# A change to a kernel

A Trainium2 kernel in raw Bass. Each change is traced through the code before it is run; then its result is given, and at the end why.

## The inputs

From the reference program:

~~~python
kernel_name = 'mk_vit_tower_d2_tok_img768_r4_1c9512'
~~~

The reference program's inputs, by name, type and shape:

~~~text
x: float32 [16, 3, 96, 96]
L0_tok_W_proj: float32 [192, 768]
L0_tok_b_proj: float32 [192]
L0_attn_gamma: float32 [192]
L0_attn_beta: float32 [192]
L0_attn_w_qkv: float32 [192, 2304]
L0_attn_w_out: float32 [768, 192]
L0_attn_b_out: float32 [192]
L0_ffn_w_in: float32 [1024, 192]
L0_ffn_g_in: float32 [192]
L0_ffn_w_out: float32 [192, 512]
L0_ffn_g_out: float32 [512]
L1_attn_qkv_weight: float32 [576, 192]
L1_attn_q_bias: float32 [192]
L1_attn_v_bias: float32 [192]
L1_attn_proj_weight: float32 [192, 192]
L1_attn_proj_bias: float32 [192]
L1_attn_ttt_lr_weight: float32 [12, 1, 192]
L1_attn_ttt_lr_bias: float32 [12, 1]
L1_attn_ttt_norm_weight: float32 [12, 16]
L1_attn_ttt_norm_bias: float32 [12, 16]
L1_attn_W1: float32 [12, 16, 16]
L1_attn_b1: float32 [12, 1, 16]
L1_ffn_gate_w: float32 [8, 192]
L1_ffn_w13: float32 [8, 1024, 192]
L1_ffn_w2: float32 [8, 192, 512]
L1_ffn_norm_w: float32 [8, 192]
~~~

## The kernel

This version passes the check below. Parts that the changes do not touch are left out, as marked.

~~~python
import math
from contextlib import ExitStack
import numpy as np
import concourse.bass as bass
from concourse import mybir
F32, F16, U32 = mybir.dt.float32, mybir.dt.float16, mybir.dt.uint32
ALU, ACT, AX = mybir.AluOpType, mybir.ActivationFunctionType, mybir.AxisListType
B, NP, D = 16, 36, 192
T = B * NP
CPP = 768
KC = CPP // 128
NT = -(-T // 128)
HF = D // 2
DT = D - 128
XW = 128 + 2 * DT
AH, AD = 12, 64
HP = AH // 2
PAIRS = B // 2
FH = 512
TH, TD = 12, 16
G3 = 3
TT = -(-B // G3)
TR = G3 * NP
# ... lines 24 to 29 left out
QCOLS = ((0, T // 2 + 64 - NP), (T // 2 + 64 - NP, T))
PARTS = ((0, 0), (0, 1), (1, 0))
# ... lines 32 to 38 stand in the diff
             "d": "down", "m": "wmean"}
WV_AT = 2 * AH * AD
TABLES = ("tri", "iota", "iota8", "slot", "tid", "bmask", "hsel", "bd")
ROWS = {}
# ... lines 43 to 45 left out
    ROWS[_name] = (_at, _n)
# ... lines 47 to 50 left out
def tower(nc, d, out):
    ctx = ExitStack()
    with ctx:
        def sb(name, shape, dt=F32):
            return ctx.enter_context(nc.sbuf_tensor(name, shape, dt))
        def sem(name):
            return ctx.enter_context(nc.semaphore(name))
# ... lines 58 to 61 left out
        V_W, K_W, WQKV_W = B * HP * 128, HP * B * 72, 2 * 3 * AH * AD
        arenaV = sb("arena_v", [128, V_W])
        arenaK = sb("arena_k", [128, K_W + WQKV_W])
# ... lines 65 to 80 left out
        def carve(at, *dims, rows=128, dt=F32):
            n = int(np.prod(dims))
            w = n if dt == F32 else (n + 1) // 2
            assert at[0] + w <= A2W, (at, w)
            v = arena[0:rows, at[0]:at[0] + w]
            at[0] += w
            if dt != F32:
                v = v.bitcast(dt)
            if len(dims) == 2:
                v = v.rearrange("p (a b) -> p a b", a=dims[0])
            if len(dims) == 3:
                v = v.rearrange("p (a b c) -> p a b c", a=dims[0], b=dims[1])
            if len(dims) == 4:
                v = v.rearrange("p (a b c e) -> p a b c e", a=dims[0], b=dims[1], c=dims[2])
            return v
        at = [0]
# ... lines 97 to 105 left out
        at = [KC * T]
        y = carve(at, 3, FH)
        sg = carve(at, 4, FH)
        junk = carve(at, FH)
# ... lines 110 to 132 stand in the diff
        oh = carve(at, NT, CAP, dt=F16)
        ohT = carve(at, len(LATE), 2, T, rows=SH, dt=F16)
        posb = carve(at, T, rows=SH, dt=F16)
        zp2 = [carve(at, 3, CAP, dt=F16) for _ in range(2)]
# ... lines 137 to 153 left out
        tok16 = carve(at, 2, NT, E, dt=F16)
        tok_at, sum_at = carve(at, 2, E, rows=SH).bitcast(U32), carve(at, 2, E, rows=SH).bitcast(U32)
        empty = carve(at, 2, E, rows=SH)
# ... lines 157 to 164 stand in the diff
            return rows[0:r, o:o + n]
        cols = sb("cols", [HF, 10])
        nw = sb("nw", [128, 2, E])
        idf, idh = sb("idf", [128, 128]), sb("idh", [128, 128], F16)
# ... lines 169 to 174 left out
        bmask = sb("bmask", [TR, G3])
        hsel = sb("hsel", [HF, 2, TH])
        bd = sb("bd", [HF + 1, HF])
        stage_a, stage2 = sb("stage_a", [128, 4 * FH]), sb("stage2", [128, 4, D])
        wide = arena[:, KC * T:KC * T + 4 * FH]
        ohc = stage_a[:, 0:NT * CAP].bitcast(F16).rearrange("p (x i n) -> p x i n", x=2, i=NT)
# ... lines 181 to 187 stand in the diff
        wpj = sb("wpj", [HF, 2, D])
        gateT = sb("gateT", [HF, 2, E])
# ... lines 190 to 193 left out
        am2, c2, ssq = sb("am2", [128, NT]), sb("c2", [128, NT]), sb("ssq", [128, NT])
        wsum, mw, sw, mwd = sb("wsum", [128, 2]), sb("mw", [128, 2]), sb("sw", [128, 2]), sb("mwd", [128, 2])
# ... lines 196 to 202 stand in the diff
        cws, cwx = sb("cws", [SH, 2, E]), sb("cwx", [SH, 2, 2 * E])
# ... lines 204 to 206 left out
        free = [sem(f"bank{i}_evacuated") for i in range(8)]
        full = [sem(f"bank{i}_filled") for i in range(8)]
        dve_s, act_s, pool_s = sem("dve_step"), sem("act_step"), sem("pool_step")
        ln_arg, ln_pow, ln_x = sem("ln_arg"), sem("ln_pow"), sem("ln_x")
        ld = {}
        def loaded(name):
            name = "tables" if name in TABLES else name
            if name not in ld:
                ld[name] = sem(f"loaded_{name}")
            return ld[name]
        zeroed = sem("zeroed")
        v_stored, vbd_loaded = sem("v_stored"), [sem(f"v_of_pair{p}_loaded") for p in range(PAIRS)]
        exped, rinved, normed, hbias = sem("exped"), sem("rinved"), sem("normed"), sem("hbias")
        rows_made = sem("ttt_rows_made")
        x_round, yg_done, sq_done, arg2, pow2, y_scale, c1_done, yi_done = (sem(n) for n in (
            "xi_rounded", "y_times_g", "ysq_done", "y_arg", "y_pow", "y_scale", "c1_done", "yi_quantised"))
# ... lines 223 to 228 stand in the diff
            "patch_hi", "patch_lo", "wv_hi", "wv_lo", "wqk_high_negated", "wo_high_negated"))
        wk_lo, wq_lo, wo_lo = (sem(n) for n in ("wk_low_added", "wq_low_added", "wo_low_added"))
        xn_hi, xn_lo, q_hi, k_hi, v_hi, p_hi, p_lo, ao_hi = (sem(n) for n in (
            "xn_hi", "xn_lo", "q_hi", "k_hi", "v_hi", "p_hi", "p_lo", "ao_hi"))
        tt_sq, tt_var, tt_sqrt, tt_sig, tt_g = (sem(n) for n in (
            "ttt_square", "ttt_var", "ttt_sqrt", "ttt_sigmoid", "ttt_grad"))
        tw_hi, tw_lo, x1_hi = (sem(n) for n in ("ttt_weight_hi", "ttt_weight_lo", "ttt_x_hi"))
        z_squared, e_done, o_done = (sem(n) for n in ("ttt_z_squared", "ttt_rstd_spread", "ttt_out"))
        mk_done, lam, ex1, cw_done, xs_f, xs_hi, xs_done = (sem(n) for n in (
            "mask_done", "logit_gap", "gap_exp", "cw_done", "xs_scaled", "xs_hi", "xs_lo"))
        oh_done, oht_done, z_hi, act_hi, act_lo, yp_done = (sem(n) for n in (
            "onehot", "onehotT", "z_hi", "act_hi", "act_lo", "y_split"))
        cleared, placed, x_stored, picked, tok_done, tok_rows, sw_done, y_scaled = (sem(n) for n in (
            "scratch_cleared", "zero_made", "x_rows_stored", "choices_onehot", "tokens_marked", "token_rows",
            "slot_weights", "y_weighted"))
        summed = [sem(f"rows_added_to_sum{k}") for k in range(2)]
        sum_loaded = [sem(f"sum{k}_loaded") for k in range(2)]
        zr_loaded = [sem(f"rows_of_expert{e}_loaded") for e in range(E)]
        fin, stored = sem("output_ready"), sem("output_stored")
        use, count = {}, [0] * 8
        ring = [0, list(range(8))]
        def plan(*key, at=None):
            if at is None:
                at = ring[1][ring[0] % len(ring[1])]
                ring[0] += 1
            use[key] = (at, count[at])
            count[at] += 1
        for i in range(NT):
            plan("embed", i)
        for i in range(NT):
            plan("xnT", i)
        for i in range(NT):
            for c in range(2):
# ... lines 262 to 269 stand in the diff
        IDLE = ring[1][ring[0] % 8]
        idle_from = count[IDLE]
        ring = [0, [(IDLE + 1 + b) % 8 for b in range(7)]]
        planned(BANKS_OF_FFN)
# ... lines 274 to 280 stand in the diff
                for j in range(2):
                    for m in range(2):
                        plan("Q", j, m)
# ... lines 284 to 323 left out
        def claim(eng, *key):
            b, n = use[key]
            if n:
                eng.wait_ge(free[b], n)
            return bank[b]
        def wait_full(eng, *key):
            b, n = use[key]
            eng.wait_ge(full[b], n + 1)
            return bank[b]
        def wait_evac(eng, *key):
            b, n = use[key]
            eng.wait_ge(free[b], n + 1)
        def fills(ins, *key):
            ins.then_inc(full[use[key][0]], 1)
        def frees(ins, *key):
            ins.then_inc(free[use[key][0]], 1)
        class Steps:
            def __init__(self, eng, s):
                self.eng, self.s, self.n = eng, s, 0
            def do(self, ins):
                ins.then_inc(self.s, 1)
                self.n += 1
            def settle(self):
                if self.n:
                    self.eng.wait_ge(self.s, self.n)
            def then(self, ins):
                self.do(ins)
                self.settle()
# ... lines 352 to 360 left out
        def negate_high(act, e):
            act.wait_ge(expert_loaded[e], 32)
            nc.scalar.activation(w13p[e][:, 1], w13p[e][:, 0], ACT.Copy, scale=-1.0).then_inc(negated, 1)
            nc.scalar.activation(w2p[e][:, 1], w2p[e][:, 0], ACT.Copy, scale=-1.0).then_inc(negated, 1)
# ... lines 365 to 370 left out
        def _(sp):
            def load(dst, name, src=None):
                sp.dma_start(dst, d[name] if src is None else src).then_inc(loaded(name), 16)
            for k in range(KC):
                sp.dma_start(xraw[:, k, :], d["xT"][:, k, :]).then_inc(loaded(f"x{k}"), 16)
                sp.dma_start(wpraw[:, k, :], d["wpT"][:, k, :]).then_inc(loaded(f"x{k}"), 16)
# ... lines 377 to 382 left out
            sp.wait_ge(loaded("wk"), 16)
            sp.wait_ge(loaded("wq"), 16)
            load(rows[:, 0:o], "rows", d["rows"][0:o].partition_broadcast(128))
            load(rows[:, o + n:], "rows", d["rows"][o + n:].partition_broadcast(128))
            load(stage13, "w_in")
# ... lines 388 to 398 stand in the diff
                wait_evac(sp, "v", i, 1)
                sp.dma_start(v_scr[128 * i:128 * i + r, :], v_sb[0:r, i].rearrange("p h c x -> p (h c x)")).then_inc(v_stored, 16)
            sp.wait_ge(v_stored, 16 * NT)
            sp.wait_ge(zeroed, 2)
# ... lines 403 to 409 left out
            for k in range(2):
                sp.dma_start(y_sum[k].rearrange("(i p) d -> p i d", p=128),
                             zero[:, 0:D].unsqueeze(1).broadcast_to([128, NT + 1, D])).then_inc(cleared, 16)
# ... lines 413 to 429 left out
        def _(pe):
            mm, tr = nc.tensor.matmul, nc.tensor.transpose
# ... lines 432 to 449 left out
            pe.wait_ge(loaded("idh"), 16)
            def x_transposed(key, ln, tiles=range(NT)):
                pe.wait_ge(loaded("idf"), 16)
# ... lines 453 to 476 left out
            def weight_sums():
                bk = claim(pe, "wmean")
                pe.wait_ge(wq_part, 2)
                pe.wait_ge(zeroed, 1)
# ... lines 481 to 483 left out
            def keys_queries(hp, n):
                for key, o, (c0, c1) in (("k", AH * AD, KCOLS[n]), ("q", 0, QCOLS[n])):
                    bk = claim(pe, key, hp, n)
                    pe.wait_ge(wk_lo if key == "k" else wq_lo, 16)
# ... lines 488 to 515 left out
            def values(p):
# ... lines 517 to 525 left out
                fills(ins, "PV", p)
            def transposed(p, c):
                bk = claim(pe, "PT", p, c)
                pe.wait_ge((p_hi, p_lo)[c], p + 1)
# ... lines 530 to 544 stand in the diff
                keys_queries(hp, 1)
            scores(0)
            scores(1)
            keys_queries(5, 1)
# ... lines 549 to 559 stand in the diff
            transposed(2, 1)
            scores(6)
# ... lines 562 to 587 left out
            pe.wait_ge(loaded("tri"), 16)
# ... lines 589 to 653 left out
            pe.wait_ge(tw_lo, 2)
            pe.wait_ge(zeroed, 3)
# ... lines 656 to 667 stand in the diff
            for jo in range(2):
                for n in range(2):
                    bk = claim(pe, "Q", jo, n)
                    for m, (a_, w_) in enumerate(PARTS):
# ... lines 672 to 676 left out
            pe.wait_ge(loaded("tables"), 16 * len(TABLES))
            pe.wait_ge(zeroed, 4)
            def weight_gradient(t):
                pe.wait_ge(tt_g, t // 3 + 1)
                wait_evac(pe, "A", t)
# ... lines 682 to 687 left out
            def new_state(u):
                if u == 0:
                    pe.wait_ge(bdw1_done, 3)
# ... lines 691 to 727 left out
            pe.wait_ge(loaded("wpj"), 16)
# ... lines 729 to 744 left out
            pe.wait_ge(loaded("gateT"), 16)
# ... lines 746 to 755 left out
            pe.wait_ge(loaded("tables"), 16 * len(TABLES))
# ... lines 757 to 874 left out
        def _(dve):
            st_ = Steps(dve, dve_s)
            v = nc.vector
            def stats(i, A, c, second=None):
# ... lines 879 to 883 left out
                v.tensor_scalar(arg[0:r, i:i + 1], mv[0:r, i, 1:2], A, c, ALU.mult, ALU.add).then_inc(ln_arg, 1)
# ... lines 885 to 891 left out
            for k in range(KC):
                dve.wait_ge(x_hi, 2 * k + 2)
                v.tensor_tensor(xpT[:, 1, k, :], xraw[:, k, :], xpT[:, 0, k, :], ALU.subtract).then_inc(x_lo, 1)
                v.tensor_tensor(wp16[:, 1, k, :], wpraw[:, k, :], wp16[:, 0, k, :], ALU.subtract).then_inc(x_lo, 1)
            dve.wait_ge(loaded("row_proj"), 16)
# ... lines 897 to 899 left out
                frees(v.tensor_tensor(h[0:r, i, :], bk[0:r, 0:D], row("b_proj", r), ALU.add), "embed", i)
# ... lines 901 to 906 left out
            v.tensor_tensor(wqkv[:, 1, :, 1536:], wqkvraw[:, :, 1536:], wqkv[:, 0, :, 1536:], ALU.subtract).then_inc(wv_lo, 1)
            for i in range(NT):
                r = rows_of(i)
                dve.wait_ge(xn_hi, i + 1)
                v.tensor_tensor(x16[:, 1, :, 128 * i:128 * i + r], xnT[:, :, 128 * i:128 * i + r],
                                x16[:, 0, :, 128 * i:128 * i + r], ALU.subtract).then_inc(xn_lo, 1)
# ... lines 913 to 919 left out
            def kq_low(hp, n):
                bk = wait_full(dve, "k", hp, n)
                dve.wait_ge(k_hi, HP * n + hp + 1)
# ... lines 923 to 929 left out
                dve.wait_ge(q_hi, HP * n + hp + 1)
# ... lines 931 to 933 left out
            def state_sums():
                dve.wait_ge(loaded("rows"), 32)
                dve.wait_ge(loaded("w1s"), 16)
                dve.wait_ge(loaded("bd"), 16 * len(TABLES))
# ... lines 938 to 941 left out
                st_.do(v.tensor_tensor(b1c[:].rearrange("p (a b) -> p a b", b=TD), row("b1", TR).rearrange("p (a b) -> p a b", b=TD),
                                       b1m[:].unsqueeze(2).broadcast_to([TR, TH, TD]), ALU.subtract))
                st_.then(v.tensor_tensor(w1s[:, :, :], w1s[:, :, :], wmean[:, :].unsqueeze(2).broadcast_to([HF, 2, TD]), ALU.subtract))
            def state_weights():
                for j in range(2):
# ... lines 947 to 953 stand in the diff
                bk = wait_full(dve, "wo", i)
                dve.wait_ge(hbias, 1)
                frees(v.tensor_tensor(h[0:r, i, :], bk[0:r, 0:D], h[0:r, i, :], ALU.add), "wo", i)
# ... lines 957 to 964 left out
            def weight_means():
# ... lines 966 to 972 left out
                dve.sem_inc(w_scaled, 1)
# ... lines 974 to 979 left out
            def softmax_low(p):
# ... lines 981 to 983 left out
                v.tensor_tensor(P16[:, p % 2, 1, :], P[:, p % 3, :], P16[:, p % 2, 0, :], ALU.subtract).then_inc(p_lo, 1)
# ... lines 985 to 1044 left out
            dve.wait_ge(zeroed, 1)
# ... lines 1046 to 1060 left out
            softmax_low(1)
# ... lines 1062 to 1068 stand in the diff
            softmax_differences(5)
            softmax_sums(4)
# ... lines 1071 to 1107 left out
            y_scales(0)
            gated(3)
# ... lines 1110 to 1116 stand in the diff
            y_scales(3)
            y_largest(4)
# ... lines 1119 to 1131 left out
            def heads(ap, n):
                return ap[:, n * NH3:(n + 1) * NH3]
            def flat(x, n):
                return x[:, 3 * n:3 * n + 3, :].rearrange("p t (h c) -> p (t h) c", c=TD)
            def bc(ap):
                return ap.unsqueeze(2).broadcast_to([TR, NH3, TD])
# ... lines 1138 to 1144 stand in the diff
                st_.then(v.tensor_reduce(a, flat(SQ, n), AX.X, ALU.add))
                v.tensor_scalar(a, a, 1.0 / TD, 1e-6, ALU.mult, ALU.add).then_inc(tt_var, 1)
            def head_rstd(n, k):
                a, b_, c_ = heads(hv[0], n), heads(hv[1], n), heads(hv[2], n)
# ... lines 1149 to 1154 left out
            def w_step(t):
                for j in range(2):
# ... lines 1157 to 1159 left out
                    ins = v.tensor_tensor(Wt[:, t % 2, j, :].rearrange("p (g n) -> p g n", g=G3),
                                          bk[0:HF + 1, 0:G3 * HF].rearrange("p (g n) -> p g n", g=G3),
                                          bd[:, :].unsqueeze(1).broadcast_to([HF + 1, G3, HF]), ALU.mult)
                    frees(ins, "gW", t, j)
# ... lines 1164 to 1191 stand in the diff
            def rstd_spread(n):
                head_rstd(n, 2 + n + 1)
                rb = heads(hv[1], n).rearrange("p (t h) -> p t h", h=TH).unsqueeze(3).broadcast_to([TR, 3, TH, TD])
                v.tensor_copy(E32[:, 3 * n:3 * n + 3, :].rearrange("p t (h c) -> p t h c", c=TD), rb).then_inc(e_done, 1)
# ... lines 1196 to 1211 left out
                ins.then_inc(o_done, 1)
            dve.wait_ge(rows_made, 1)
# ... lines 1214 to 1220 stand in the diff
            gradient(1)
# ... lines 1222 to 1240 left out
            for i in range(NT):
                r = rows_of(i)
                v.tensor_scalar(xs[0:r, i, :], h[0:r, i, :], mv[0:r, i, 0:1], rs[0:r, NT + i:NT + i + 1],
                                ALU.subtract, ALU.mult).then_inc(xs_f, 1)
            bk = wait_full(dve, "logits")
            dve.wait_ge(zeroed, 5)
# ... lines 1247 to 1255 left out
            v.tensor_tensor(wts[:, :, 0], top[:, :, 1], top[:, :, 0], ALU.subtract).then_inc(lam, 1)
            st_.settle()
            st_.then(v.tensor_copy(topf[:], topi[:]))
            dve.wait_ge(loaded("tables"), 16 * len(TABLES))
# ... lines 1260 to 1265 left out
            def x_low(tiles):
                for i in tiles:
                    r = rows_of(i)
                    dve.wait_ge(xs_hi, i + 1)
                    v.tensor_tensor(xsp[0:r, 1, i, 0:D], xs[0:r, i, :], xsp[0:r, 0, i, 0:D], ALU.subtract).then_inc(xs_done, 1)
# ... lines 1271 to 1279 left out
            dve.wait_ge(loaded("tables"), 16 * len(TABLES))
# ... lines 1281 to 1311 left out
            def activated_low(e):
# ... lines 1313 to 1315 left out
                v.tensor_tensor(actp2[e % 2][:, 1], actf[:, :, :], actp2[e % 2][:, 0], ALU.subtract).then_inc(act_lo, 1)
            def routing_weights():
# ... lines 1318 to 1326 left out
                v.tensor_tensor(wx16[:, :, :, E:], wm[:], wx16[:, :, :, 0:E], ALU.subtract).then_inc(cw_done, 1)
# ... lines 1328 to 1353 left out
            def y_weighed(e):
# ... lines 1355 to 1366 left out
                v.tensor_tensor(yp2[n][:, 1], yf[:, :, :], yp2[n][:, 0], ALU.subtract).then_inc(yp_done, 1)
# ... lines 1368 to 1408 left out
        def _(act):
# ... lines 1410 to 1414 left out
            for k in range(KC):
                act.wait_ge(loaded(f"x{k}"), 32)
                a(xpT[:, 0, k, :], xraw[:, k, :], ACT.Copy).then_inc(x_hi, 1)
                a(wp16[:, 0, k, :], wpraw[:, k, :], ACT.Copy).then_inc(x_hi, 1)
            act.wait_ge(loaded("cols"), 16)
            act.wait_ge(loaded("wv"), 16)
            a(wqkv[:, 0, :, 1536:], wqkvraw[:, :, 1536:], ACT.Copy).then_inc(wv_hi, 1)
            for i in range(NT):
                r = rows_of(i)
                if i == 2:
                    act.wait_ge(loaded("wk"), 16)
                    a(wqkv[:, 1, :, 768:1536], wqkv[:, 0, :, 768:1536], ACT.Copy, scale=-1.0).then_inc(wqk_negated, 1)
                bk = wait_full(act, "xnT", i)
# ... lines 1428 to 1431 left out
                wait_evac(act, "xnT", i)
                a(x16[:, 0, :, 128 * i:128 * i + r], xnT[:, :, 128 * i:128 * i + r], ACT.Copy).then_inc(xn_hi, 1)
            act.wait_ge(loaded("wq"), 16)
            a(wqkv[:, 1, :, 0:768], wqkv[:, 0, :, 0:768], ACT.Copy, scale=-1.0).then_inc(wqk_negated, 1)
            for i in range(NT):
                r = rows_of(i)
                for c in range(2):
                    bk = wait_full(act, "v", i, c)
                    a(v_sb[0:r, i, 6 * c:6 * c + 6, :, 0], bk[0:r, 0:384].rearrange("p (h c) -> p h c", h=6),
                      ACT.Copy).then_inc(v_hi, 1)
            def kq_high(hp, n):
# ... lines 1443 to 1450 left out
                a(qT[:, 0, hp, c0:c1], bk[:, 0:c1 - c0], ACT.Copy, scale=AD ** -0.5).then_inc(q_hi, 1)
            def weight_summed(w, n):
                act.wait_ge(loaded("w_in"), 16)
                act.wait_ge(loaded("w_out2"), 16)
# ... lines 1455 to 1457 left out
            def read_high(p):
                bk = wait_full(act, "PV", p)
                a(aoT[:, 0, :, 72 * p:72 * p + 72], bk[:, 0:432].rearrange("p (h q) -> p h q", h=HP),
                  ACT.Copy).then_inc(ao_hi, 1)
            def softmax_high(p):
# ... lines 1463 to 1465 left out
                a(P16[:, p % 2, 0, :], P[:, p % 3, :], ACT.Copy).then_inc(p_hi, 1)
# ... lines 1467 to 1474 left out
            act.wait_ge(zeroed, 1)
# ... lines 1476 to 1479 left out
            act.wait_ge(loaded("woT"), 16)
            a(woT[:, 1], woT[:, 0], ACT.Copy, scale=-1.0).then_inc(wo_negated, 1)
# ... lines 1482 to 1491 left out
            exponential(3)
# ... lines 1493 to 1498 stand in the diff
            transposes_copied(2, 1)
# ... lines 1500 to 1513 left out
            act.wait_ge(loaded("wa"), 16)
            wait_full(act, "S", PAIRS - 1)
            a(wa16[:, 0], wa[:, :, :], ACT.Copy).then_inc(tw_hi, 1)
# ... lines 1517 to 1524 left out
            transposes_copied(7, 0)
# ... lines 1526 to 1534 stand in the diff
            read_high(7)
# ... lines 1536 to 1596 left out
            for i in range(NT):
                r = rows_of(i)
                bk = wait_full(act, "x1T", i)
                a(xnp[:, 0, :, 128 * i:128 * i + r], bk[0:HF, 0:256].rearrange("p (j n) -> p j n", j=2)[:, :, 0:r],
                  ACT.Copy).then_inc(x1_hi, 1)
            negate_high(act, 0)
            def k_masked(t):
                bk = wait_full(act, "A", t)
                for b in range(G3):
                    ins = a(Km[:, G3 * t + b, :, 0:HF], bk[0:TR, 0:D].rearrange("p (j n) -> p j n", j=2), ACT.Copy,
                            scale=bmask[:, b:b + 1])
                frees(ins, "A", t)
# ... lines 1609 to 1616 stand in the diff
                if u >= 3:
                    wait_full(act, "var", 0)
                a(sqf[:, u % 3], z, ACT.Square).then_inc(z_squared, 1)
                frees(a(zT[:, u], z, ACT.Copy), "Z", u)
            def roots(k):
# ... lines 1622 to 1625 left out
                    wait_evac(act, "var", n)
                a(hv[1][:, n * 36:n * 36 + 36], hv[0][:, n * 36:n * 36 + 36], ACT.Sqrt).then_inc(tt_sqrt, 1)
# ... lines 1628 to 1633 stand in the diff
            for t in range(1, 3):
                k_masked(t)
            table(ACT.Sqrt)
            for j in range(2):
                for n in range(2):
                    bk = wait_full(act, "Q", j, n)
# ... lines 1640 to 1647 stand in the diff
            for u in range(3):
                z_out(u)
# ... lines 1650 to 1666 left out
            for i in range(NT):
                r = rows_of(i)
                act.wait_ge(xs_f, i + 1)
                a(xsp[0:r, 0, i, 0:D], xs[0:r, i, :], ACT.Copy).then_inc(xs_hi, 1)
# ... lines 1671 to 1677 left out
            def z_high(e):
# ... lines 1679 to 1682 left out
                a(zp2[e % 2][:, 2, :], bk[:, CAP:2 * CAP], ACT.Copy, scale=nw[:, 1, e:e + 1]).then_inc(z_hi, 1)
# ... lines 1684 to 1696 left out
            def activated_high(e):
# ... lines 1698 to 1701 left out
                a(actp2[e % 2][:, 0], actf[:, :, :], ACT.Copy).then_inc(act_hi, 1)
            def y_scaled_copy(e):
                act.wait_ge(sw_done, 1)
                bk = wait_full(act, "y", e)
                a(ys[:, e, 0:D], bk[0:SH, 0:D], ACT.Copy, scale=cws[:, 0, e:e + 1]).then_inc(y_scaled, 1)
# ... lines 1707 to 1720 left out
        def _(pool):
# ... lines 1722 to 1729 left out
            st_.do(g.memset(pmagic[:], MAGIC))
            st_.do(g.memset(am[:], 0.0))
# ... lines 1732 to 1737 stand in the diff
                g.dma_start(wqkv[:, 0, :, c:c + AH * AD], d["wqkv"][:, :, c:c + AH * AD]).then_inc(loaded(name), 16)
# ... lines 1739 to 1742 left out
            def weight_low(n, w, w16):
                pool.wait_ge(tw_hi, n + 1)
                g.tensor_tensor(w16[:, 1], w[:, :, :], w16[:, 0], ALU.subtract).then_inc(tw_lo, 1)
# ... lines 1746 to 1753 left out
            g.memset(arenaV[0:72, :], 0.0).then_inc(zeroed, 1)
            g.dma_start(woT[:, 0], d["woT"]).then_inc(loaded("woT"), 16)
            pool.wait_ge(ln_x, NT)
            pool.wait_ge(loaded("rows"), 32)
# ... lines 1758 to 1763 left out
            st_.settle()
# ... lines 1765 to 1777 stand in the diff
                pool.wait_ge(rinved, p + 1)
                pv = P[:, p % 3, :].rearrange("p (h k) -> p h k", k=NP)
                g.tensor_tensor(pv, pv, ri[:, p % 2, :].unsqueeze(2).broadcast_to([128, AH, NP]), ALU.mult).then_inc(normed, 1)
# ... lines 1781 to 1790 left out
            def y_weighed_by_norm(i):
                r = rows_of(i)
                wait_evac(pool, "up", i)
                g.tensor_tensor(sg[0:r, i % 4, :], y[0:r, i % 3, :], row("g_out", r), ALU.mult).then_inc(yg_done, 1)
# ... lines 1795 to 1799 left out
            y_weighed_by_norm(4)
# ... lines 1801 to 1807 stand in the diff
                ins = g.tensor_tensor(h[0:r, i, :], h[0:r, i, :], row("pb", r), ALU.add)
# ... lines 1809 to 1812 left out
            pool.wait_ge(loaded("tables"), 16 * len(TABLES))
# ... lines 1814 to 1817 left out
            g.memset(q32[HF:HF + 1, :, :], 1.0).then_inc(zeroed, 1)
# ... lines 1819 to 1823 left out
            for i in range(NT):
# ... lines 1825 to 1828 left out
                if i == 1:
                    wait_full(pool, "proj", NT - 1)
                    st_.then(g.memset(lg[:], 0.0))
                    g.memset(posf[:], 0.0).then_inc(zeroed, 1)
# ... lines 1833 to 1862 left out
def laid_out(x):
# ... lines 1864 to 1869 left out
    rows = [x["L1_attn_v_bias"], x["L0_tok_b_proj"], x["L1_attn_ttt_lr_bias"].reshape(-1), x["L0_attn_b_out"], x["L0_ffn_g_in"],
# ... lines 1871 to 1885 left out
        "wa": tiles(qkv[0:2 * D].T, HF),
        "wvT": tiles(qkv[2 * D:].T, HF),
        "wkn": tiles(qkv[D:2 * D], HF),
        "lrT": tiles(x["L1_attn_ttt_lr_weight"].reshape(TH, D).T, HF),
# ... lines 1890 to 1918 left out
~~~

## The check

Each version is built for the chip and then run in the instruction-level simulator with its race detector on. The run must end, and the outputs must be finite and agree with the reference within bounds. A version can fail by a data race, a semaphore race, a deadlock, NaN or inf, wrong values, a read of memory that it has not written, or a refusal by the build. The simulator fills memory that was never written with NaN and refuses most reads of bytes that still belong to an earlier tile. The race detector takes semaphore waits and drains, with what follows from them, as order. Queue order serves between TensorE's matmuls and transposes, except in the row-tile case below; on another engine it does not order a compute instruction's write after an earlier compute instruction's read, whatever the distance. It also counts as data races, when nothing orders them, two engines on one PSUM bank and 32-partition quadrant, reads included; two matmuls from different row tiles of one tiling mode into one bank and quadrant; and two Pool instructions in which different Q7 cores both read or both write the same 16 partitions, the cores being counted from each operand's start partition. A wait on an engine's compute instruction covers its earlier compute instructions. Most reads of SBUF or PSUM bytes last written under another tensor's name are refused, padding included.

## Change 1, to the kernel above

~~~diff
--- before.py
+++ after.py
@@ -32,7 +32,7 @@
 MAGIC = 12582912.0
 BANKS_OF_ATTENTION = (
     "k00 q00 k10 q10 k20 q20 k30 q30 k40 q40 k50 q50 k01 q01 k11 q11 k21 q21 k31 q31 k41 q41 S0 S1 k51 q51 S2 S3 "
-    "T00 wz S4 T01 T10 T11 S5 V0 T20 T21 S6 V1 T30 V2 T31 T40 S7 V3 T41 T50 o0 V4 T51 o1 T60 V5 T61 T70 T71 V6 m o2 V7").split()
+    "T00 wz S4 T01 T10 T11 wy S5 V0 T20 T21 S6 V1 T30 V2 T31 T40 S7 V3 T41 T50 o0 V4 T51 o1 T60 V5 T61 T70 T71 V6 m o2 V7").split()
 BANKS_OF_FFN = (
     "o3 x0 o4 g0 u0 x1 x2 g1 u1 g2 u2 x3 x4 g3 u3 g4 u4 y0 d0 y1 y2 y3 d1 d2 y4 d3 d4").split()
 BANK_KEYS = {"k": "k", "q": "q", "S": "S", "T": "PT", "V": "PV", "o": "wo", "x": "xiT", "g": "gate", "u": "up", "y": "yiT",
@@ -110,23 +110,24 @@
         yiT = carve(at, 2, 4, 128, dt=F16)
         xiT = carve(at, 2, T, rows=HF, dt=F16)
         at = [0]
-        CZ = carve(at, TT, 2 * D + TH, rows=TR)
-        XH = carve(at, TT, D, rows=TR)
+        CZ = carve(at, TT, 2 * D, rows=TR)
+        YL = carve(at, TT, D + TH, rows=TR)
         GG = carve(at, TT, D, rows=TR)
         SQ = carve(at, TT, D, rows=TR)
-        E32 = XH
         zT = CZ[0:HF, :, 0:2 * TR].rearrange("p t (j n) -> p t j n", j=2)
         Km = carve(at, TT * G3, 2, HF + 1, rows=TR)
         q32 = carve(at, 2, TT * TR, rows=HF + 1)
         Wt = carve(at, 2, 2, G3 * HF, rows=HF + 1)
         sqf = carve(at, G3, 2, TR, rows=HF)
+        E32 = carve(at, TT, D, rows=TR)
         o_w7 = 3 * (EW13 + EW2)
         def weight_parts(n, rows=HF):
             nonlocal o_w7
             v = arenaK[0:rows, o_w7:o_w7 + 2 * n].bitcast(F16).rearrange("p (x j n) -> p x j n", x=2, j=2)
             o_w7 += 2 * n
             return v
-        wa16, wb16 = weight_parts(2 * D), weight_parts(2 * D + TH)
+        wa16, wb16 = weight_parts(2 * D), weight_parts(3 * D + TH, rows=HF + 1)
+        yw = arenaK[0:HF + 1, o_w7:o_w7 + 2 * D].rearrange("p (j n) -> p j n", j=2)
         at = [0]
         xs = carve(at, NT, D)
         xsp = carve(at, 2, NT, XW, dt=F16)
@@ -157,8 +158,10 @@
         wts = carve(at, NT, 4)
         h = sb("h", [128, NT, D])
         xc = sb("xc", [128, NT, D])
-        xnT = sb("xnT", [HF, 2, TT * TR])
-        xnp = xnT[:, :, :].rearrange("p j n -> p (j n)").bitcast(F16).rearrange("p (x j n) -> p x j n", x=2, j=2)
+        xnT1 = sb("xnT", [HF + 1, 2, TT * TR])
+        xnT = xnT1[0:HF, :, :]
+        xnp1 = xnT1[:, :, :].rearrange("p j n -> p (j n)").bitcast(F16).rearrange("p (x j n) -> p x j n", x=2, j=2)
+        xnp = xnp1[0:HF]
         rows = sb("rows", [128, NROW])
         def row(name, r=128):
             o, n = ROWS[name]
@@ -181,7 +184,7 @@
         stage13 = stage_a[0:HF, :].rearrange("p (j n) -> p j n", j=2)
         wiq, w2q = sb("wiq", [HF, 2, 2 * FH], F16), sb("w2q", [128, 4, D], F16)
         wa = sb("wa", [HF, 2, 2 * D])
-        wb = sb("wb", [HF, 2, 2 * D + TH])
+        wb = sb("wb", [HF + 1, 2, 2 * D + TH])
         wkn = sb("wkn", [HF, 2, D])
         w1s = sb("w1s", [HF, 2, TD])
         bdw1 = sb("bdw1", [HF + 1, 2, HF])
@@ -196,7 +199,8 @@
         tail = 4 * (EW13 + EW2)
         hv = [arenaV[0:TR, tail + TT * TH * n:tail + TT * TH * (n + 1)] for n in range(6)]
         sig = arenaV[0:TR, tail + TT * TH * 6:tail + TT * TH * 7].rearrange("p (t h) -> p t h", t=TT)
-        rowb = rows[0:TR, 0:2 * D + TH]
+        bdw2 = row("b_proj", HF + 1).rearrange("p (j n) -> p j n", j=2)
+        halves = row("vb", HF + 1).rearrange("p (h c) -> p h c", c=TD // 2)
         gam2, b1c = row("b_out", TR), row("b1", TR)
         wmean = sb("wmean", [HF, 2])
         b1m = sb("b1m", [TR, TH])
@@ -223,6 +227,7 @@
         wq_part, wq_sum, wq_done = sem("weight_sums"), sem("weights_clipped"), sem("weights_quantised")
         w_scaled, w_rounded = sem("weight_scales"), sem("weights_rounded")
         bdw1_done = sem("bdw1_done")
+        bdw2_done, bias_rows = sem("bdw2_done"), sem("bias_rows")
         expert_loaded = [sem(f"expert{e}_loaded") for e in range(E)]
         negated = sem("expert_hi_negated")
         x_hi, x_lo, wv_hi, wv_lo, wqk_negated, wo_negated = (sem(n) for n in (
@@ -262,8 +267,8 @@
                 plan("v", i, c)
         def planned(names):
             for n in names:
-                if n == "wz":
-                    plan("wz")
+                if n in ("wz", "wy"):
+                    plan(n)
                 else:
                     plan(BANK_KEYS[n[0]], *(int(c) for c in n[1:]))
         planned(BANKS_OF_ATTENTION)
@@ -274,7 +279,7 @@
         for i in range(NT):
             plan("x1T", i)
         for n in range(2):
-            for key in ("B", "A"):
+            for key in ("B", "Y", "A"):
                 for t in range(3 * n, 3 * n + 3):
                     plan(key, t)
             if n == 0:
@@ -388,11 +393,13 @@
             load(stage2[:], "w_out2")
             for name, t in [("tri", tri), ("iota", iota), ("iota8", iota8), ("slot", slot),
                             ("tid", tid),
-                            ("bmask", bmask), ("hsel", hsel), ("bd", bd), ("nw", nw), ("wvT", wb[:, :, D:2 * D]),
+                            ("bmask", bmask), ("hsel", hsel), ("bd", bd), ("nw", nw), ("wvT", wb[0:HF, :, D:2 * D]),
                             ("wkn", wkn), ("w1s", w1s), ("wpj", wpj), ("gateT", gateT)]:
                 load(t if name == "wvT" else t[:], name)
             load(wa[:], "wa")
-            load(wb[:, :, 2 * D:], "lrT")
+            load(wb[0:HF, :, 2 * D:], "lrT")
+            o, n = ROWS["lrb"]
+            load(wb[HF:HF + 1, 0, 2 * D:], "lrT", d["rows"][o:o + n].partition_broadcast(1))
             for i in range(NT):
                 r = rows_of(i)
                 wait_evac(sp, "v", i, 0)
@@ -530,15 +537,15 @@
                 for hp in range(HP):
                     ins = tr(bk[0:72, :].bitcast(F16)[:, 128 * hp:128 * hp + 128], P16[:, p % 2, c, 72 * hp:72 * hp + 72], idh[:])
                 fills(ins, "PT", p, c)
-            def state_kernels():
-                bk = claim(pe, "wz")
-                pe.wait_ge(bdw1_done, 2)
+            def state_kernels(key, kernels, ready, n):
+                bk = claim(pe, key)
+                pe.wait_ge(ready, n)
                 pe.wait_ge(loaded("wkn"), 16)
                 for c in range(2):
                     for j in range(2):
-                        ins = mm(bk[0:HF, D * c + HF * j:D * c + HF * j + HF], wkn[:, j, HF * c:HF * c + HF], bdw1[0:HF, j, :],
+                        ins = mm(bk[0:HF, D * c + HF * j:D * c + HF * j + HF], wkn[:, j, HF * c:HF * c + HF], kernels[0:HF, j, :],
                                  start=True, stop=True)
-                fills(ins, "wz")
+                fills(ins, key)
             for hp in range(HP):
                 keys_queries(hp, 0)
             for hp in range(5):
@@ -549,11 +556,12 @@
             scores(2)
             scores(3)
             transposed(0, 0)
-            state_kernels()
+            state_kernels("wz", bdw1, bdw1_done, 2)
             scores(4)
             transposed(0, 1)
             transposed(1, 0)
             transposed(1, 1)
+            state_kernels("wy", bdw2, bdw2_done, 1)
             scores(5)
             values(0)
             transposed(2, 0)
@@ -656,12 +664,12 @@
             for i in range(NT):
                 wait_evac(pe, "x1T", i)
             def ttt_linear(grp):
-                for key, w, o, n in (("B", wb16, 0, 2 * D + TH), ("A", wa16, D, D)):
+                for key, w, x, o, n in (("B", wb16, xnp1, 0, 2 * D), ("Y", wb16, xnp1, 2 * D, D + TH), ("A", wa16, xnp, D, D)):
                     for t in range(3 * grp, 3 * grp + 3):
                         bk = claim(pe, key, t)
                         for m, (a_, w_) in enumerate(PARTS):
                             for j in range(2):
-                                ins = mm(bk[0:TR, 0:n], xnp[:, a_, j, TR * t:TR * t + TR], w[:, w_, j, o:o + n],
+                                ins = mm(bk[0:TR, 0:n], x[:, a_, j, TR * t:TR * t + TR], w[:, w_, j, o:o + n],
                                          start=m + j == 0, stop=m == 2 and j == 1)
                         fills(ins, key, t)
             ttt_linear(0)
@@ -947,7 +955,7 @@
                     v.tensor_tensor(bdw1[0:HF, j, :].rearrange("p (a b) -> p a b", b=TD),
                                     w1s[:, j, :].unsqueeze(1).broadcast_to([HF, HF // TD, TD]),
                                     bd[0:HF, :].rearrange("p (a b) -> p a b", b=TD), ALU.mult).then_inc(bdw1_done, 1)
-                st_.do(v.tensor_copy(rowb[:, D:2 * D], b1c[:]))
+                v.tensor_copy(wb[HF:HF + 1, 0, D:2 * D], b1c[HF:HF + 1, :]).then_inc(bias_rows, 1)
                 v.tensor_copy(bdw1[HF:HF + 1, :, :].rearrange("p j n -> p (j n)"), b1c[HF:HF + 1, :]).then_inc(bdw1_done, 1)
             def residual(i):
                 r = rows_of(i)
@@ -1062,7 +1070,7 @@
             softmax_sums(2)
             bk = wait_full(dve, "wz")
             dve.wait_ge(rows_made, 1)
-            frees(v.tensor_copy(wb[:, :, D:2 * D], bk[0:HF, 0:2 * D].rearrange("p (c n) -> p c n", c=2)), "wz")
+            frees(v.tensor_copy(wb[0:HF, :, D:2 * D], bk[0:HF, 0:2 * D].rearrange("p (c n) -> p c n", c=2)), "wz")
             softmax_differences(4)
             softmax_sums(3)
             softmax_low(2)
@@ -1110,7 +1118,8 @@
             y_largest(2)
             y_scales(1)
             dve.wait_ge(tw_hi, 2)
-            v.tensor_tensor(wb16[:, 1], wb[:, :, :], wb16[:, 0], ALU.subtract).then_inc(tw_lo, 1)
+            v.tensor_tensor(wb16[:, 1, :, 0:2 * D + TH], wb[:, :, :], wb16[:, 0, :, 0:2 * D + TH], ALU.subtract)
+            v.tensor_tensor(wb16[:, 1, :, 2 * D + TH:], yw[:, :, :], wb16[:, 0, :, 2 * D + TH:], ALU.subtract).then_inc(tw_lo, 1)
             y_largest(3)
             gated(4)
             y_scales(2)
@@ -1138,7 +1147,7 @@
             def linear(n):
                 for t in range(3 * n, 3 * n + 3):
                     bk = wait_full(dve, "B", t)
-                    frees(v.tensor_tensor(CZ[:, t, :], bk[0:TR, 0:2 * D + TH], rowb[:, :], ALU.add), "B", t)
+                    frees(v.tensor_copy(CZ[:, t, :], bk[0:TR, 0:2 * D]), "B", t)
             def key_variance(n):
                 dve.wait_ge(tt_sq, n + 1)
                 a = heads(hv[0], n)
@@ -1164,28 +1173,27 @@
             def gradient(n):
                 head_rstd(n, n + 1)
                 r_ = heads(hv[1], n)
-                z = CZ[:, 3 * n:3 * n + 3, D:2 * D]
-                xh, gg, sq = flat(XH, n), flat(GG, n), flat(SQ, n)
-                st_.then(v.tensor_tensor(XH[:, 3 * n:3 * n + 3, :].rearrange("p t (h c) -> p t h c", c=TD),
-                                         z.rearrange("p t (h c) -> p t h c", c=TD),
-                                         r_.rearrange("p (t h) -> p t h", h=TH).unsqueeze(3).broadcast_to([TR, 3, TH, TD]), ALU.mult))
-                st_.then(v.tensor_tensor(GG[:, 3 * n:3 * n + 3, :], XH[:, 3 * n:3 * n + 3, :],
-                                         gam2[:, :].unsqueeze(1).broadcast_to([TR, 3, D]), ALU.mult))
-                st_.then(v.tensor_tensor(GG[:, 3 * n:3 * n + 3, :], GG[:, 3 * n:3 * n + 3, :], CZ[:, 3 * n:3 * n + 3, 0:D], ALU.add))
-                st_.do(v.tensor_tensor(sq, gg, xh, ALU.mult))
-                st_.do(v.tensor_reduce(heads(hv[3], n), gg, AX.X, ALU.add))
-                st_.settle()
-                st_.then(v.tensor_reduce(heads(hv[4], n), sq, AX.X, ALU.add))
-                st_.do(v.tensor_scalar(heads(hv[4], n), heads(hv[4], n), 1.0 / TD, None, ALU.mult))
-                st_.do(v.tensor_scalar(heads(hv[3], n), heads(hv[3], n), 1.0 / TD, None, ALU.mult))
-                st_.settle()
+                c = slice(3 * n, 3 * n + 3)
+                z, sq, gg = CZ[:, c, D:2 * D], SQ[:, c, :], GG[:, c, :]
+                def by_head(x):
+                    return x.rearrange("p t (h c) -> p t h c", c=TD)
+                def spread(x):
+                    return x.rearrange("p (t h) -> p t h", h=TH).unsqueeze(3).broadcast_to([TR, 3, TH, TD])
+                wait_evac(dve, "B", 3 * n + 2)
+                wait_evac(dve, "Y", 3 * n + 2)
+                st_.do(v.tensor_tensor(heads(hv[3], n), r_, r_, ALU.mult))
+                st_.then(v.tensor_tensor(by_head(gg), by_head(YL[:, c, TH:]), spread(r_), ALU.mult))
+                st_.then(v.tensor_tensor(gg, gg, CZ[:, c, 0:D], ALU.add))
+                st_.then(v.tensor_tensor(sq, gg, z, ALU.mult))
+                st_.then(v.tensor_reduce(heads(hv[4], n), flat(SQ, n), AX.X, ALU.add))
                 dve.wait_ge(tt_sig, n + 1)
                 st_.do(v.scalar_tensor_tensor(out=heads(hv[5], n), in0=r_, scalar=-1.0 / (TD * NP),
-                                              in1=sig[:, 3 * n:3 * n + 3, :].rearrange("p t h -> p (t h)"), op0=ALU.mult, op1=ALU.mult))
-                st_.then(v.tensor_tensor(sq, xh, bc(heads(hv[4], n)), ALU.mult))
+                                              in1=sig[:, c, :].rearrange("p t h -> p (t h)"), op0=ALU.mult, op1=ALU.mult))
+                st_.then(v.scalar_tensor_tensor(out=heads(hv[4], n), in0=heads(hv[4], n), scalar=1.0 / TD,
+                                                in1=heads(hv[3], n), op0=ALU.mult, op1=ALU.mult))
+                st_.then(v.tensor_tensor(by_head(sq), by_head(z), spread(heads(hv[4], n)), ALU.mult))
                 st_.then(v.tensor_tensor(gg, gg, sq, ALU.subtract))
-                st_.then(v.tensor_tensor(gg, gg, bc(heads(hv[3], n)), ALU.subtract))
-                v.tensor_tensor(gg, gg, bc(heads(hv[5], n)), ALU.mult).then_inc(tt_g, 1)
+                v.tensor_tensor(flat(GG, n), flat(GG, n), bc(heads(hv[5], n)), ALU.mult).then_inc(tt_g, 1)
             def state_variance(n):
                 bk = wait_full(dve, "var", n)
                 frees(v.tensor_scalar(heads(hv[0], n), bk[0:TR, 0:NH3], 1.0 / TD, 1e-6, ALU.mult, ALU.add), "var", n)
@@ -1214,7 +1222,6 @@
             linear(0)
             key_variance(0)
             gradient(0)
-            linear(1)
             key_variance(1)
             for t in range(3):
                 w_step(t)
@@ -1493,6 +1500,8 @@
             transposes_copied(0, 1)
             transposes_copied(1, 0)
             transposes_copied(1, 1)
+            bk = wait_full(act, "wy")
+            frees(a(yw[0:HF], bk[0:HF, 0:2 * D].rearrange("p (c n) -> p c n", c=2), ACT.Copy), "wy")
             softmax_high(2)
             exponential(4)
             transposes_copied(2, 0)
@@ -1526,9 +1535,12 @@
             transposes_copied(7, 1)
             read_high(6)
             wait_evac(act, "wz")
-            act.wait_ge(loaded("lrT"), 16)
+            wait_evac(act, "wy")
+            act.wait_ge(loaded("lrT"), 32)
             act.wait_ge(rows_made, 1)
-            a(wb16[:, 0], wb[:, :, :], ACT.Copy).then_inc(tw_hi, 1)
+            act.wait_ge(bias_rows, 2)
+            a(wb16[:, 0, :, 0:2 * D + TH], wb[:, :, :], ACT.Copy)
+            a(wb16[:, 0, :, 2 * D + TH:], yw[:, :, :], ACT.Copy).then_inc(tw_hi, 1)
             act.wait_ge(w_scaled, 1)
             a(stage13[:], stage13[:], ACT.Identity, scale=sw[0:HF, 0:1], bias=pmagic[0:HF, 0:1]).then_inc(w_rounded, 1)
             a(stage2[:], stage2[:], ACT.Identity, scale=sw[:, 1:2], bias=pmagic[:, 0:1]).then_inc(w_rounded, 1)
@@ -1609,8 +1621,13 @@
             def z_square(n):
                 wait_evac(act, "B", 3 * n + 2)
                 a(SQ[:, 3 * n:3 * n + 3, :], CZ[:, 3 * n:3 * n + 3, D:2 * D], ACT.Square).then_inc(tt_sq, 1)
+            def copied(key, to, t):
+                bk = wait_full(act, key, t)
+                n = to.shape[2]
+                frees(a(to[:, t, :], bk[0:TR, 0:n], ACT.Copy), key, t)
             def rates(n):
-                a(sig[:, 3 * n:3 * n + 3, :], CZ[:, 3 * n:3 * n + 3, 2 * D:], ACT.Sigmoid).then_inc(tt_sig, 1)
+                wait_evac(act, "Y", 3 * n + 2)
+                a(sig[:, 3 * n:3 * n + 3, :], YL[:, 3 * n:3 * n + 3, 0:TH], ACT.Sigmoid).then_inc(tt_sig, 1)
             def z_out(u):
                 bk = wait_full(act, "Z", u)
                 z = bk[0:HF, 0:2 * TR].rearrange("p (j n) -> p j n", j=2)
@@ -1628,6 +1645,8 @@
             table(ACT.Sqrt)
             act.wait_ge(loaded("tables"), 16 * len(TABLES))
             z_square(0)
+            for t in range(3):
+                copied("Y", YL, t)
             k_masked(0)
             roots(0)
             rates(0)
@@ -1640,8 +1659,12 @@
                     ins = a(q32[0:HF, j, 288 * n:288 * n + 288], bk[0:HF, 0:288], ACT.Identity, bias=cols[:, 8 + j:9 + j])
                     frees(ins, "Q", j, n)
             for t in range(3, 6):
+                copied("B", CZ, t)
+            z_square(1)
+            for t in range(3, 6):
+                copied("Y", YL, t)
+            for t in range(3, 6):
                 k_masked(t)
-            z_square(1)
             roots(1)
             rates(1)
             table(ACT.Sqrt)
@@ -1732,6 +1755,8 @@
             st_.do(g.memset(rs[:], 1.0))
             st_.do(g.memset(qT[:, :, :, T:], 0.0))
             st_.settle()
+            st_.then(g.memset(wb[HF:HF + 1, 1, :], 0.0))
+            st_.settle()
             g.memset(arenaK[:, 0:K_W], 0.0).then_inc(zeroed, 1)
             pool.wait_ge(loaded(f"x{KC - 1}"), 32)
             for name, c in (("wk", AH * AD), ("wq", 0)):
@@ -1765,13 +1790,37 @@
             pool.wait_ge(hbias, 1)
             for name in ("wvT", "wa", "tables"):
                 pool.wait_ge(loaded(name), 16 * len(TABLES) if name == "tables" else 16)
-            st_.do(g.tensor_tensor(rowb[:, 0:D], row("tb", TR), row("vb", TR), ALU.subtract))
+            o, n = ROWS["tb"]
+            o2, n2 = ROWS["vb"]
+            st_.then(g.tensor_tensor(wb[HF:HF + 1, 0, 0:D], rows[HF:HF + 1, o:o + n], rows[HF:HF + 1, o2:o2 + n2], ALU.subtract))
             st_.do(g.tensor_tensor(gam2[:], row("tg", TR), row("tg", TR), ALU.mult))
-            st_.then(g.tensor_tensor(wb[:, :, 0:D], wa[:, :, D:2 * D], wb[:, :, D:2 * D], ALU.subtract))
+            st_.then(g.tensor_tensor(wb[0:HF, :, 0:D], wa[:, :, D:2 * D], wb[0:HF, :, D:2 * D], ALU.subtract))
             for j in range(2):
-                st_.do(g.tensor_tensor(wb[:, j, 0:D], wb[:, j, 0:D], row("tg", HF), ALU.mult))
-            st_.then(g.tensor_tensor(rowb[:, 0:D], rowb[:, 0:D], row("tg", TR), ALU.mult))
+                st_.do(g.tensor_tensor(wb[:, j, 0:D], wb[:, j, 0:D], row("tg", HF + 1), ALU.mult))
+            st_.settle()
             pool.sem_inc(rows_made, 1)
+            def head_means(to, x):
+                half = (lambda v, a, b: v[:, :, :, a:b]) if len(x.shape) == 4 else (lambda v, a, b: v[:, :, a:b])
+                st_.then(g.tensor_tensor(to, half(x, 0, 8), half(x, 8, 16), ALU.add))
+                for c in (4, 2, 1):
+                    st_.then(g.tensor_tensor(half(to, 0, c), half(to, 0, c), half(to, c, 2 * c), ALU.add))
+                st_.then(g.tensor_scalar(half(to, 0, 1), half(to, 0, 1), 1.0 / TD, None, ALU.mult))
+            t_heads = wb[:, :, 0:D].rearrange("p j (h c) -> p j h c", c=TD)
+            head_means(halves.rearrange("p (j h) c -> p j h c", j=2), t_heads)
+            st_.do(g.tensor_tensor(t_heads, t_heads, halves.rearrange("p (j h) c -> p j h c", j=2)[:, :, :, 0:1].broadcast_to([HF + 1, 2, TH, TD]),
+                                   ALU.subtract))
+            pool.wait_ge(bdw1_done, 3)
+            y_heads = bdw2[:, :, :].rearrange("p j (h c) -> p (j h) c", c=TD)
+            st_.then(g.tensor_tensor(bdw2[:], bdw1[:], gam2[0:HF + 1, :].rearrange("p (j n) -> p j n", j=2), ALU.mult))
+            head_means(halves[:, 0:TH, :], y_heads)
+            st_.do(g.tensor_tensor(y_heads, y_heads, halves[:, 0:TH, 0:1].broadcast_to([HF + 1, TH, TD]), ALU.subtract))
+            st_.settle()
+            pool.sem_inc(bdw2_done, 1)
+            wait_full(pool, "q", HP - 1, 1)
+            st_.then(g.memset(yw[HF:HF + 1, 1, :], 0.0))
+            st_.do(g.tensor_copy(yw[HF:HF + 1, 0, :].rearrange("p (j n) -> p j n", j=2), bdw2[HF:HF + 1, :, :]))
+            st_.settle()
+            pool.sem_inc(bias_rows, 1)
             pool.wait_ge(wo_negated, 1)
             g.dma_start(woT[:, 1], d["woT"], accum_op=ALU.add).then_inc(wo_lo, 16)
             for p in range(PAIRS):
@@ -1801,7 +1850,11 @@
             power(arg2, 5, 4, NT, pow2)
             for i in range(NT):
                 power(ln_arg, 2 * NT + i + 1, i, 0, ln_pow)
-            g.memset(xnp[:, :, :, T:], 0.0).then_inc(zeroed, 1)
+            st_.settle()
+            st_.then(g.memset(xnp[:, :, :, T:], 0.0))
+            st_.then(g.memset(xnp1[HF:HF + 1, 0, :, :], 1.0))
+            st_.then(g.memset(xnp1[HF:HF + 1, 1, :, :], 0.0))
+            pool.sem_inc(zeroed, 1)
             pool.wait_ge(ln_x, 2 * NT)
             for i in range(NT):
                 r = rows_of(i)
~~~

### Trace

1. Hunks, in order.
- Bank plan: `wy` goes between `T11` and `S5`.
- Carve: CZ narrows to 384, YL (204) is new, XH goes, E32 gets its own space. wb16 widens to 588 columns and 97 rows. yw is new in arenaK.
- xnT and wb gain partition 96.
- rowb goes. bdw2 takes the `b_proj` row and halves takes `vb`.
- New semaphores are bdw2_done and bias_rows. The planner gets `wy` and six `Y` banks.
- SP: wvT and lrT go to rows 0:96, and a second lrT DMA goes to row 96.
- PE: `state_kernels` runs twice, and `ttt_linear` has keys B, Y, A.
- DVE: bias copy, wz copy, split wb16 low, plain `linear`, new `gradient`, and `linear(1)` removed.
- ACT: yw copy, split wb16 high, `copied`, reordered group 1.
- Pool: row-96 memsets, head means, bdw2, yw row, xnp row.

2. Space. In arenaK, o_w7 = 3·EW, where EW = EW13+EW2. wa16 takes 768 words, wb16 2·588 = 1176 and yw 384, so the end is 3·EW+2328. arenaK has 6912+4608 = 11520. arenaV must hold 4·EW+504 in 12288, so EW ≤ 2946 and the end is at most 11166. That fits. In arena, the new sum is 2304+1224+1152+1152+3492+1296+1152+648+1152 = 13572 words against 12420 before. A2W is in omitted lines, so this limit cannot be checked.

3. Does yw destroy live attention data? It starts at 3·EW+1944. If EW is at least 1656 it lies in the wqkv part; EW is left out. Pool writes row 96 after `wait_full(pool, "q", HP - 1, 1)`. ACT writes rows 0:96 after `wait_full(act, "wy")`, and PE issues wy after q51. Matmuls complete in program order by the Trainium skill's TensorE page, so wqkv reads have ended. Nothing printed contradicts the placement.

4. Who writes all of wb before ACT reads it? Rows 0:96 come from Pool (0:192), DVE (192:384, from wz) and DMA (384:396). Row 96, j=1 is `g.memset(wb[HF:HF+1, 1, :], 0.0)`. Row 96, j=0 is Pool 0:192, DVE b1c at 192:384 and the lrb DMA at 384:396. ACT waits wz, wy, lrT 32 (two DMAs of 16), rows_made and bias_rows 2. The centring of 0:D comes after rows_made, but Pool's bias_rows increment follows it and a settle. yw row 96 also precedes that increment. DVE's wz copy touches D:2D only. Closed by `act.wait_ge(bias_rows, 2)`.

5. The high and low parts: ACT's first wb16 copy has no increment, but the second does on the same engine, and that wait covers the first. The DVE pair with tw_lo is alike. wb16's column ranges 0:396 and 396:588 cover all 588.

6. Pool cores. An operand starting at partition 96 puts core 0 where a 97-row operand puts core 6, so each needs a wait. The wb row subtraction follows a settle and is `st_.then`. The products settle before rows_made. Each `head_means` step is `then`. The t_heads subtraction is `do`, but the bdw2 multiply after it is `then`, so halves is reused only after settling. y_heads settles before the yw memset, and both yw instructions settle. For xnp, the first memset starts at 0 and is waited for, which covers any earlier power write; the row-96 memsets follow one by one. `pool.sem_inc(zeroed, 1)` comes after that settle and remains the third count, as `pe.wait_ge(zeroed, 3)` wants.

7. Shapes. halves is 24×8; as [97,2,12,8] it matches t_heads [97,2,12,16] halved. bdw2 [97,2,96] becomes [97,12,16] and uses halves[:,0:12]. Each has at most three free dimensions. The Pool operands are all SBUF.

8. Arithmetic. The bias row in xnp is 1 in the high part and 0 in the low; PARTS gives w0+w1 for j=0 and zero for j=1. Y holds lr in 0:12 and centred z·gam2 in 12:204, matching `YL[:, c, TH:]` and `0:TH`. The old form was gg − mean(gg) − xh·mean(gg·xh), with xh = z·r. Centred columns make mean(gg) zero, and xh·mean(gg·xh) = z·r²·mean(gg·z), which hv[3] = r² and the 1/TD factor supply. The last factor still carries −r·sig/(TD·NP). Values agree.

9. Overwrites in rows. bdw2 overwrites `b_proj`, which DVE read for embed. Pool waits `bdw1_done` 3, from later DVE work, so the order holds. gam2 is settled before use and halves follows the settled read of vb.

10. Attention banks on an eight-bank ring: wy reuses the bank of S2, S5 that of S3, V0 that of T00, T20 that of wz, T21 that of S4 and V2 that of wy. T21 already needs `softmax_low(2)`, which DVE issues after `softmax_differences(4)`, so that claim adds no cycle. ACT frees wy before `softmax_high(2)`. PE claims wy after T11 in both plan and code.

11. Can Pool block? Pool now waits `bdw1_done` 3 and q51 before normalising pair 0. q51 is issued before T00, so that wait closes. bdw1_done 3 comes from `state_weights`; if DVE called it after `softmax_low(0)`, a cycle would stand: low(0) needs normed 1, which needs Pool past this wait. The call lies in omitted lines. PE first needs bdw1_done at wz, after T00, so PE does not settle the position. The doubt stays open.

12. TTT order. PE fills B0-2, Y0-2, A0-2, the Q banks, then B3-5, Y3-5, A3-5. DVE frees B0-2; ACT frees the rest in the same order. `roots(0)` needs tt_var 1, which needs only z_square(0). DVE's `key_variance(1)` waits for tt_sq 2, which ACT reaches after Q and B3-5; neither needs w_step. No cycle is seen.

13. zT aliases CZ, and gradient now reads z late. Does z_out overwrite it? z_out(0) follows `roots(1)`, whose variance comes from key_variance(1), after gradient(0) on DVE; roots' wait line is left out. For u ≥ 3, the former gradient(1) read CZ 0:D in its third operation, with no externally waited increment between there and tt_g. Any event that ordered z_out after that read therefore comes at tt_g or later, and also covers the new z reads. E32 no longer shares XH.

14. ACT's `copied("B", ...)` and z_square(1) are joined by wait_evac of B5; rates by wait_evac of Y. gradient waits on B and Y before reading. In it, hv[3] and hv[5] each settle before use.

15. No certain fault was found. The riskiest new access is ACT's read of wb row 96, closed by `act.wait_ge(bias_rows, 2)`. What remains are the unseen place of `state_weights` (a deadlock if late) and the unseen A2W. The forecast is a pass, with deadlock the leading alternative.

Verdict before the run: it passes the check (chance of passing: 66 in 100).

### Result

The version passed the check.

## Why change 1 passed

A near version failed with a data race:

~~~text
RaceCondition: Serialization hazard (Pool instruction with Q7 core 6 writing SBUF partitions 96-111 then Pool instruction with Q7 core 0 writing SBUF partitions 96-111): the earlier instruction is Pool instruction #13 and engine Pool is only synchronized with Pool instructions through #4 when the current instruction issues; two Q7 cores both reading, or both writing, the same 16 SBUF partitions at the same time can corrupt data and hang the Pool engine (seen on trn2 hardware). Make the Pool engine wait for the earlier instruction's completion before it issues the current one.
Earlier instruction:
[cut]
~~~

From that version to this one:

~~~diff
--- before.py
+++ after.py
@@ -1755,5 +1755,6 @@
             st_.do(g.memset(rs[:], 1.0))
             st_.do(g.memset(qT[:, :, :, T:], 0.0))
-            st_.do(g.memset(wb[HF:HF + 1, 1, :], 0.0))
+            st_.settle()
+            st_.then(g.memset(wb[HF:HF + 1, 1, :], 0.0))
             st_.settle()
             g.memset(arenaK[:, 0:K_W], 0.0).then_inc(zeroed, 1)
@@ -1792,5 +1793,5 @@
             o, n = ROWS["tb"]
             o2, n2 = ROWS["vb"]
-            st_.do(g.tensor_tensor(wb[HF:HF + 1, 0, 0:D], rows[HF:HF + 1, o:o + n], rows[HF:HF + 1, o2:o2 + n2], ALU.subtract))
+            st_.then(g.tensor_tensor(wb[HF:HF + 1, 0, 0:D], rows[HF:HF + 1, o:o + n], rows[HF:HF + 1, o2:o2 + n2], ALU.subtract))
             st_.do(g.tensor_tensor(gam2[:], row("tg", TR), row("tg", TR), ALU.mult))
             st_.then(g.tensor_tensor(wb[0:HF, :, 0:D], wa[:, :, D:2 * D], wb[0:HF, :, D:2 * D], ALU.subtract))
@@ -1817,5 +1818,5 @@
             pool.sem_inc(bdw2_done, 1)
             wait_full(pool, "q", HP - 1, 1)
-            st_.do(g.memset(yw[HF:HF + 1, 1, :], 0.0))
+            st_.then(g.memset(yw[HF:HF + 1, 1, :], 0.0))
             st_.do(g.tensor_copy(yw[HF:HF + 1, 0, :].rearrange("p (j n) -> p j n", j=2), bdw2[HF:HF + 1, :, :]))
             st_.settle()
@@ -1850,8 +1851,8 @@
             for i in range(NT):
                 power(ln_arg, 2 * NT + i + 1, i, 0, ln_pow)
-            st_.do(g.memset(xnp[:, :, :, T:], 0.0))
-            st_.do(g.memset(xnp1[HF:HF + 1, 0, :, :], 1.0))
-            st_.do(g.memset(xnp1[HF:HF + 1, 1, :, :], 0.0))
             st_.settle()
+            st_.then(g.memset(xnp[:, :, :, T:], 0.0))
+            st_.then(g.memset(xnp1[HF:HF + 1, 0, :, :], 1.0))
+            st_.then(g.memset(xnp1[HF:HF + 1, 1, :, :], 0.0))
             pool.sem_inc(zeroed, 1)
             pool.wait_ge(ln_x, 2 * NT)
~~~

The change puts bias rows at partition 96, so several Pool instructions now have operands that start there. In a Pool instruction the Q7 cores are counted from the operand's start partition, a rule the check states. Partitions 96-111 therefore belong to core 0 of a row-96 instruction and to core 6 of one that starts at partition 0. Two such instructions that both read or both write these partitions must be separated by a wait that covers the earlier one's completion, or by an explicit drain.

The place most easily broken is the first row-96 memset. Before it stand `st_.do(g.memset(rs[:], 1.0))` and other unwaited memsets. The passing version puts `st_.settle()` in front of `st_.then(g.memset(wb[HF:HF + 1, 1, :], 0.0))`, and `then` waits for it before the arenaK memset.

The near version issued that memset with `st_.do` and no settle before it. Its message reports core 6 writing 96-111, then core 0 writing 96-111, with Pool synchronized only through #4 while the earlier instruction is #13. The message does not name the pair; the low numbers make the wb memset after one of the opening memsets likely. The xnp group of the near version also issued its row-96 memsets with no wait printed between them and earlier Pool work; its `xnp[:, :, :, T:]` memset covers only partitions 0-95, since `xnp = xnp1[0:HF]`, and so does not itself touch 96-111.

On a chip. No chip run of this version is shown, and a pass in the simulator leaves that open.

The trace in hindsight. The forecast was right. Step 6 decides it: it applies the start-partition rule and finds the waits around the wb subtraction, the head means, yw and xnp. It passes over the first wb memset, where the near version likely failed, and its `settle` line.

What step 6 says of xnp holds: the wait after the first memset comes before the row-96 memsets issue, and by the check's rule it covers the earlier Pool instructions too.

Steps 2, 3 and 11 rested on left-out lines (A2W, EW, the place of `state_weights`), and step 13 partly on the wait in `roots`. The pass settles for the simulator the doubts on space and on the Pool deadlock.

To carry over. When a change adds Pool instructions whose operands start at another partition than their neighbours', such as a lone row 96, look for a completion wait both before and after each one, the first in the program included.
